# A change to a kernel

A Trainium2 kernel in raw Bass for eight cores. Each change is traced through the code before it is run; then its result is given, and at the end why.

## The inputs

From the reference program:

~~~python
kernel_name = 'mk_seq_postln_d1_jaxref_1024_821260'
def setup_inputs(seed: int = 0):
    np.random.seed(seed)
    _w = jnp.asarray
    def _L0_attn_setup():
        import jax, jax.numpy as jnp
        import numpy as np
        from math import sqrt
        DIM, RANK, NHEADS = (1024, 64, 16)
        B, T = (2, 2048)
        key = jax.random.key(seed)
        kx, kq, kk, kv = jax.random.split(key, 4)
        QK_a = sqrt(6.0 / (RANK + DIM))
        VO_a = sqrt(6.0 / (NHEADS * DIM + DIM))
        x = jax.random.normal(kx, (B, T, DIM), dtype=jnp.float32)
        Q = jax.random.uniform(kq, (NHEADS, RANK, DIM), jnp.float32, -QK_a, QK_a)
        K = jax.random.uniform(kk, (NHEADS, RANK, DIM), jnp.float32, -QK_a, QK_a)
        VO = jax.random.uniform(kv, (NHEADS, DIM, DIM), jnp.float32, -VO_a, VO_a)
        return {'x': x, 'Q': Q, 'K': K, 'VO': VO}
    _L0_attn_in = _L0_attn_setup()
    def _L0_ffn_setup():
        import jax, jax.numpy as jnp
        import numpy as np
        D_MODEL, D_FF, RANK = (1024, 4096, 256)
        B, S = (4, 4096)
        key = jax.random.key(seed)
        ks = jax.random.split(key, 7)
        return {'x': jax.random.normal(ks[0], (B, S, D_MODEL), dtype=jnp.float32), 'U1': jax.random.normal(ks[1], (D_MODEL, RANK), dtype=jnp.float32) * 0.02, 'V1': jax.random.normal(ks[2], (RANK, D_FF), dtype=jnp.float32) * 0.02, 'b1': jnp.zeros((D_FF,), dtype=jnp.float32), 'U2': jax.random.normal(ks[3], (D_FF, RANK), dtype=jnp.float32) * 0.02, 'V2': jax.random.normal(ks[4], (RANK, D_MODEL), dtype=jnp.float32) * 0.02, 'b2': jnp.zeros((D_MODEL,), dtype=jnp.float32)}
    _L0_ffn_in = _L0_ffn_setup()
    _d = {
        "L0_attn_x": _L0_attn_in["x"],
        "L0_attn_Q": _L0_attn_in["Q"],
        "L0_attn_K": _L0_attn_in["K"],
        "L0_attn_VO": _L0_attn_in["VO"],
        "L0_ffn_U1": _L0_ffn_in["U1"],
        "L0_ffn_V1": _L0_ffn_in["V1"],
        "L0_ffn_b1": _L0_ffn_in["b1"],
        "L0_ffn_U2": _L0_ffn_in["U2"],
        "L0_ffn_V2": _L0_ffn_in["V2"],
        "L0_ffn_b2": _L0_ffn_in["b2"],
    }
    _x0 = _d["L0_attn_x"]
    _d["L0_attn_x"] = jax.random.normal(jax.random.fold_in(jax.random.key(seed), 1), (4, 4096, 1024), dtype=_x0.dtype)
    del _x0
    return _d
~~~

## The kernel

This version passes the check below. Parts that the changes do not touch are left out, as marked.

~~~python
import contextlib
import numpy as np
import concourse.bass as bass
import concourse.mybir as mybir
from concourse.bass_utils import run_bass_kernel_spmd
F32 = mybir.dt.float32
BF = mybir.dt.bfloat16
ACT = mybir.ActivationFunctionType
ALU = mybir.AluOpType
D = 1024
T = 4096
TQ = 2048
NH = 16
R = 64
NB = 4
TB = 512
NTT = TB // 128
NUC = T // 128
NDC = D // 128
DFF = 4096
RK = 256
NFT = DFF // 128
EPS = 1e-5
QK_SCALE = 1.0 / 32.0
NM = NB * NH
NQ = 8 * NM
LEAD = 11
NST = 16
def build_nc():
    nc = bass.Bass("TRN2", target_bir_lowering=False)
    x = nc.dram_tensor("x", [T, D], F32, kind="ExternalInput").ap()
    q_in = nc.dram_tensor("q", [NH, R, D], F32, kind="ExternalInput").ap()
    k_in = nc.dram_tensor("k", [NH, R, D], F32, kind="ExternalInput").ap()
    vo_in = nc.dram_tensor("vo", [NH, D, D], F32, kind="ExternalInput").ap()
    u1_in = nc.dram_tensor("u1", [D, RK], F32, kind="ExternalInput").ap()
    v1_in = nc.dram_tensor("v1", [RK, DFF], F32, kind="ExternalInput").ap()
    b1_in = nc.dram_tensor("b1", [DFF], F32, kind="ExternalInput").ap()
    u2_in = nc.dram_tensor("u2", [DFF, RK], F32, kind="ExternalInput").ap()
    v2_in = nc.dram_tensor("v2", [RK, D], F32, kind="ExternalInput").ap()
    b2_in = nc.dram_tensor("b2", [D], F32, kind="ExternalInput").ap()
    xk_d = nc.dram_tensor("xk_d", [NH // 2, 2, 128, T // 2], BF, kind="Internal").ap()
    xq_d = nc.dram_tensor("xq_d", [NH // 2, 128, TQ], BF, kind="Internal").ap()
    h1_d = nc.dram_tensor("h1_d", [TQ, D], F32, kind="Internal").ap()
    hb_d = nc.dram_tensor("hb_d", [TQ, D], BF, kind="Internal").ap()
    y = nc.dram_tensor("y", [TQ, D], F32, kind="ExternalOutput").ap()
    sem = nc.alloc_semaphore
    with contextlib.ExitStack() as stA:
        x_tok = stA.enter_context(nc.sbuf_tensor("x_tok", [128, NUC * D], BF))
# ... lines 49 to 58 left out
        with contextlib.ExitStack() as stS:
            sb = lambda name, shape, dt: stS.enter_context(nc.sbuf_tensor(name, shape, dt))
# ... lines 61 to 66 left out
            pst = [stS.enter_context(nc.psum_tensor(f"pst{i}", [128, 1024], BF))
                   for i in range(2)]
            pp = [stS.enter_context(nc.psum_tensor(f"pp{i}", [128, 512], F32))
                  for i in range(4)]
            def tile_no(kind, i):
                if kind == "k":
                    return i
                if kind == "q":
                    return 12 + i
                return 8 + i if i < 4 else 16 + i
            def proj_no(kind, i, pr):
                n = 2 * i + (1 if kind == "q" else 0) if i < 4 else 4 + i
                return 8 * n + pr
# ... lines 80 to 95 left out
                def transpose_tile(n, src, col):
                    if n >= 2:
                        e.wait_ge(s_tpe, n - 1)
                    for dc in range(NDC):
                        tp = e.transpose(pst[n % 2].ap()[:, dc * 128:(dc + 1) * 128],
                                         src.ap()[:, col + dc * 128:col + (dc + 1) * 128],
                                         idn[:, :])
                        if dc == NDC - 1:
                            tp.then_inc(s_tp, 1)
                def x_tiles(i):
                    e.wait_ge(s_xld[i], 16)
                    for j in range(4):
                        transpose_tile(tile_no("x", 4 * i + j), x_tok, (4 * i + j) * D)
# ... lines 109 to 142 left out
            def scalar_s(e):
                def evict(n, dst, src):
                    e.wait_ge(s_tp, n + 1)
                    e.copy(dst, src).then_inc(s_tpe, 1)
                def x_evict(i):
                    if i >= 2:
                        e.wait_ge(s_pj, proj_no("q" if i - 2 < 4 else "k", i - 2, 7) + 1)
                    for j in range(4):
                        n = tile_no("x", 4 * i + j)
                        evict(n, xT[i % 2].ap().rearrange("p (dc t) -> p dc t", dc=NDC)[
                            :, :, j * 128:(j + 1) * 128],
                            pst[n % 2].ap().rearrange("p (dc t) -> p dc t", dc=NDC))
# ... lines 155 to 163 left out
            def vector_s(e):
                for i in range(8):
                    for kind in (["k", "q"] if i < 4 else ["k"]):
                        dst = xks[i % 2] if kind == "k" else xqs[i % 2]
                        for pr in range(8):
                            n = proj_no(kind, i, pr)
                            e.wait_ge(s_pj, n + 1)
                            if pr == 0 and i >= 2:
                                e.wait_ge((s_xks if kind == "k" else s_xqs)[i % 2],
                                          16 * (i // 2))
                            if kind == "k":
                                e.tensor_scalar_mul(dst.ap()[:, pr * 512:(pr + 1) * 512],
                                                    pp[n % 4].ap()[:, 0:512], QK_SCALE
                                                    ).then_inc(s_pje, 1)
                            else:
                                e.tensor_copy(dst.ap()[:, pr * 512:(pr + 1) * 512],
                                              pp[n % 4].ap()[:, 0:512]).then_inc(s_pje, 1)
# ... lines 181 to 210 left out
        s_Z = sem("s_Z")
        s_rz = sem("s_rz")
        s_tr = [sem("s_tr0"), sem("s_tr1")]
        s_attg = sem("s_attg")
        s_pTe = sem("s_pTe")
        s_vod = [sem("s_vod0"), sem("s_vod1")]
        s_vog = sem("s_vog")
        s_voe = sem("s_voe")
        s_xa = [sem(f"s_xa{tt}") for tt in range(NTT)]
        s_cst = sem("s_cst")
        s_bn1 = sem("s_bn1")
        s_ag1 = sem("s_ag1")
        s_eps1 = sem("s_eps1")
# ... lines 224 to 230 left out
        s_b2 = sem("s_b2")
        s_hT = [sem(f"s_hT{b}") for b in range(NB)]
        s_hrl = [sem("s_hrl0"), sem("s_hrl1")]
        s_hres = sem("s_hres")
# ... lines 235 to 239 left out
        s_q2e = sem("s_q2e")
        s_bn2 = sem("s_bn2")
        s_ag2 = sem("s_ag2")
        s_eps2 = sem("s_eps2")
        s_rs2 = sem("s_rs2")
        s_o = sem("s_o")
        s_y = [sem(f"s_y{b}") for b in range(NB)]
        with contextlib.ExitStack() as stH:
            sb = lambda name, shape, dt: stH.enter_context(nc.sbuf_tensor(name, shape, dt))
            ET = [sb("ET0", [128, NUC * TB], BF), sb("ET1", [128, NUC * TB], BF)]
            Es = [sb("Es0", [128, T], BF), sb("Es1", [128, T], BF)]
            xkh = [sb("xkh0", [128, T // 2], BF), sb("xkh1", [128, T // 2], BF)]
            xqh = [sb("xqh0", [128, TB], BF), sb("xqh1", [128, TB], BF)]
            vo_sb = sb("vo_sb", [128, 2 * NDC * 512], BF)
            pT = [sb("pT0", [128, NDC * TB], BF), sb("pT1", [128, NDC * TB], BF)]
            att = sb("att", [128, NTT * D], F32)
            nm = [sb("nm0", [128, NST], F32), sb("nm1", [128, NST], F32)]
            nM = sb("nM", [128, NST], F32)
            f0 = sb("f0", [128, NST], F32)
            z = [sb("z0", [128, NST], F32), sb("z1", [128, NST], F32)]
            Z = sb("Z", [128, NST], F32)
            rz = sb("rz", [128, NST], F32)
            h1b = sb("h1b", [128, D], BF)
            b1sb = sb("b1sb", [128, NFT], F32)
            bst = sb("bst", [128, 12], F32)
            mv = sb("mv", [128, 8], F32)
            rstd = sb("rstd", [128, 4], F32)
            negh = sb("negh", [128, 1], F32)
            U2sb = [Es[0], Es[1]]
            U1sb, V2sb = xkh[0], xkh[1]
            V1a = ET[0].ap()[:, 3 * 4096:4 * 4096]
            V1b = x_tok.ap()[:, 0:4096]
            hT = [ET[0].ap()[:, b * 4096:(b + 1) * 4096] for b in range(3)]
            hT.append(ET[1].ap()[:, 0:4096])
            h1b3 = ET[1].ap()[:, 4096:8192]
            hres = [x_tok.ap()[:, 4096:4096 + 8192].bitcast(F32),
                    x_tok.ap()[:, 12288:12288 + 8192].bitcast(F32)]
            b2row = x_tok.ap()[:, 20480:20480 + 2048].bitcast(F32)
            NHC = 6
            Hc = [x_tok.ap()[:, 22528 + 512 * i:22528 + 512 * (i + 1)] for i in range(NHC)]
            p1 = [x_tok.ap()[:, 25600 + 1024 * i:25600 + 1024 * (i + 1)] for i in range(2)]
            q2 = [x_tok.ap()[:, 27648 + 1024 * i:27648 + 1024 * (i + 1)] for i in range(2)]
            def res(b, tt):
                if b == 3:
                    return att.ap()[:, tt * D:(tt + 1) * D]
                return hres[b % 2][:, tt * D:(tt + 1) * D]
            def pv_no(kind, b, i):
                if kind == "u1":
                    return (0, 2, 4, 14)[b] + i
                return (6, 16, 24, 32)[b] + i
            ps_sc = stH.enter_context(nc.psum_tensor("ps_sc", [128, 2048], F32))
            pa = [stH.enter_context(nc.psum_tensor(f"pa{i}", [128, 512], F32))
                  for i in range(2)]
            pv = [stH.enter_context(nc.psum_tensor(f"pv{i}", [128, 512], F32))
                  for i in range(2)]
            def st(t, n):
                return t.ap()[:, n % NST:n % NST + 1]
            def es_half(n, half):
                return Es[n % 2].ap().rearrange("p (hf u) -> p hf u", hf=2)[
                    :, :, half * 1024:(half + 1) * 1024]
            sc_view = ps_sc.ap().rearrange("p (hf u) -> p hf u", hf=2)
            def ln1_normalise(e, b, tt):
                k = 4 * b + tt
                e.wait_ge(s_rs1, k + 1)
                a = att.ap()[:, tt * D:(tt + 1) * D]
                e.tensor_scalar(a, a, mv.ap()[:, 2 * tt:2 * tt + 1], rstd.ap()[:, tt:tt + 1],
                                ALU.subtract, ALU.mult).then_inc(s_h1, 1)
                e.wait_ge(s_h1, k + 1)
                if b < NB - 1:
                    if k >= 1:
                        e.wait_ge(s_hbst, 16 * k)
                    e.tensor_copy(h1b.ap()[:, :], a).then_inc(s_h1b, 1)
                else:
                    e.wait_ge(s_attg, 8 * NM)
                    e.tensor_copy(h1b3[:, tt * D:(tt + 1) * D], a).then_inc(s_h1b, 1)
            def tensor_a(e):
                def burst(q):
                    hd, tt, half = q // 8, (q % 8) // 2, q % 2
                    if q % 8 == 0:
                        e.wait_ge(s_hld[hd % 2], 64 * (hd // 2 + 1))
                    if q >= 1:
                        e.wait_ge(s_ex, q)
                    for c in range(2):
                        for hf in range(2):
                            r0 = 64 * hf
                            mm = e.matmul(
                                ps_sc.ap()[:, hf * 1024 + c * 512:hf * 1024 + c * 512 + 512],
                                xqh[hd % 2].ap()[r0:r0 + 64, tt * 128:(tt + 1) * 128],
                                xkh[hd % 2].ap()[r0:r0 + 64,
                                                 half * 1024 + c * 512:
                                                 half * 1024 + c * 512 + 512],
                                start=True, stop=True)
                            if c == 1:
                                mm.then_inc(s_sc, 1)
                def att_group(m, s):
# ... lines 335 to 340 left out
                    for uc in range(NUC):
                        mm = e.matmul(pa[gi % 2].ap()[:, 0:512],
                                      x_tok.ap()[:, uc * D + s * 128:uc * D + (s + 1) * 128],
                                      ET[m % 2].ap()[:, uc * 512:(uc + 1) * 512],
                                      start=(uc == 0), stop=(uc == NUC - 1))
                        if uc == NUC - 1:
                            mm.then_inc(s_attg, 1)
                def vo_group(m, s):
                    vi = 8 * m + s
                    tt, eh = s // 2, s % 2
                    if s == 0:
                        e.wait_ge(s_pTe, 8 * (m + 1))
                    if tt == 0:
                        e.wait_ge(s_vod[eh], 16 * (m + 1))
                    if vi >= 2:
                        e.wait_ge(s_voe, vi - 1)
                    for dc in range(NDC):
                        v0 = (eh * NDC + dc) * 512
                        mm = e.matmul(pv[vi % 2].ap()[:, 0:512],
                                      pT[m % 2].ap()[:, dc * 512 + tt * 128:
                                                     dc * 512 + (tt + 1) * 128],
                                      vo_sb.ap()[:, v0:v0 + 512],
                                      start=(dc == 0), stop=(dc == NDC - 1))
                        if dc == NDC - 1:
                            mm.then_inc(s_vog, 1)
                for q in range(LEAD):
                    burst(q)
                for m in range(NM + 1):
                    for s in range(8):
                        if m < NM:
                            att_group(m, s)
                        if m >= 1:
# ... lines 373 to 377 left out
            def tensor_ffn(e):
                def bank(n):
                    if n >= 2:
                        e.wait_ge(s_pve, n - 1)
                    else:
                        e.wait_ge(s_voe, 8 * NM - 1 + n)
                    return pv[n % 2].ap()[:, 0:512]
                def u1(b, rt):
                    if rt == 0:
                        e.wait_ge(s_hT[b], 64 if b == 3 else 16)
                        e.wait_ge(s_w[0], 16)
                    o = bank(pv_no("u1", b, rt))
                    for dc in range(NDC):
                        mm = e.matmul(o, U1sb.ap()[:, dc * RK + rt * 128:dc * RK + rt * 128 + 128],
                                      hT[b][:, dc * 512:(dc + 1) * 512],
                                      start=(dc == 0), stop=(dc == NDC - 1))
                        if dc == NDC - 1:
                            mm.then_inc(s_pvg, 1)
                def v1(F):
# ... lines 397 to 402 left out
                    if F >= 4:
                        e.wait_ge(s_gl, F - 3)
                    else:
                        e.wait_ge(s_ex, NQ)
                    w = V1a if ft < 16 else V1b
                    for rc in range(2):
                        c = rc * 2048 + (ft % 16) * 128
# ... lines 410 to 414 left out
                def u2(F):
                    b, ft = F // NFT, F % NFT
                    if ft == 0:
                        if b == 0:
                            e.wait_ge(s_w[3], 16)
                            e.wait_ge(s_w[4], 16)
                            e.wait_ge(s_pTe, 8 * NM)
                        else:
                            e.wait_ge(s_q2e, 2 * b)
# ... lines 424 to 429 left out
                def v2(b, i):
                    tt, dh = i // 2, i % 2
                    if i == 0:
                        e.wait_ge(s_q2e, 2 * (b + 1))
                        e.wait_ge(s_w[5], 16)
                    o = bank(pv_no("v2", b, i))
                    for r2 in range(2):
                        mm = e.matmul(o, q2[b % 2][:, r2 * 512 + tt * 128:r2 * 512 + tt * 128 + 128],
                                      V2sb.ap()[:, r2 * D + dh * 512:r2 * D + dh * 512 + 512],
                                      start=(r2 == 0), stop=(r2 == 1))
                        if r2 == 1:
                            mm.then_inc(s_pvg, 1)
# ... lines 442 to 445 left out
                for F in range(NB * NFT):
# ... lines 447 to 450 left out
                    if b < NB - 1 and ft in (4, 6):
                        u1(b + 1, (ft - 4) // 2)
                    if b >= 1 and ft >= 10 and ft % 2 == 0 and ft < 26:
                        v2(b - 1, (ft - 10) // 2)
                for i in range(8):
                    v2(NB - 1, i)
            def scalar_a(e):
                for q in range(NQ):
                    n, half = q // 2, q % 2
                    if half == 0:
                        if n >= 2:
                            e.wait_ge(s_tr[n % 2], 16 * (n // 2))
                        e.wait_ge(s_mx, q + 1)
                        bias = st(nm[0], n)
                    else:
                        e.wait_ge(s_nM, n + 1)
                        e.activation(st(f0, n), st(nm[0], n), ACT.Exp, bias=st(nM, n),
                                     scale=-1.0).then_inc(s_f, 1)
                        bias = st(nM, n)
                    e.activation(es_half(n, half), sc_view, ACT.Exp, bias=bias,
                                 accum_out=st(z[half], n)).then_inc(s_ex, 1)
                    if q >= LEAD:
                        m, s = (q - LEAD) // 8, (q - LEAD) % 8
                        turn = 8 * (m % NH) + s - 3
                        if m >= NH and 0 <= turn < 8:
                            b, tt = m // NH - 1, turn // 2
                            rows = slice(b * 512 + tt * 128, b * 512 + (tt + 1) * 128)
                            if turn % 2 == 0:
# ... lines 479 to 481 left out
                                e.dma_start(hb_d[rows, :], h1b.ap()[:, :]
                                            ).then_inc(s_hbst, 16)
                            else:
                                e.wait_ge(s_h1st, 16 * (4 * b + tt + 1))
                                nxt = slice((b + 1) * 512 + tt * 128, (b + 1) * 512 + (tt + 1) * 128)
                                e.dma_start(att.ap()[:, tt * D:(tt + 1) * D], x[nxt, :]
                                            ).then_inc(s_xa[tt], 16)
                e.wait_ge(s_b1, 16)
                e.wait_ge(s_attg, 8 * NM)
                for F in range(NB * NFT):
                    ft = F % NFT
                    e.wait_ge(s_hm, F + 1)
                    if F >= NHC:
                        e.wait_ge(s_u2, 2 * (F - NHC + 1))
                    e.activation(Hc[F % NHC], ps_sc.ap()[:, (F % 4) * 512:(F % 4) * 512 + 512],
                                 ACT.Gelu_apprx_tanh, bias=b1sb.ap()[:, ft:ft + 1]
                                 ).then_inc(s_gl, 1)
            def vector_a(e):
                def ln1_stats(b, tt, eh):
                    k = 4 * b + tt
                    e.wait_ge(s_voe, 8 * (NH * (b + 1) - 1) + 2 * tt + eh + 1)
                    e.bn_stats(bst.ap()[:, 6 * eh:6 * eh + 6],
                               att.ap()[:, tt * D + eh * 512:tt * D + eh * 512 + 512]
                               ).then_inc(s_bn1, 1)
                    if eh == 1:
                        e.wait_ge(s_bn1, 2 * (k + 1))
                        e.bn_aggr(mv.ap()[:, 2 * tt:2 * tt + 2], bst.ap()[:, 0:12]
                                  ).then_inc(s_ag1, 1)
                def ln1_norm(b, tt):
                    ln1_normalise(e, b, tt)
                def norm(n):
                    e.wait_ge(s_ex, 2 * n + 2)
                    e.scalar_tensor_tensor(st(Z, n), st(z[0], n), st(f0, n), st(z[1], n),
                                           ALU.mult, ALU.add).then_inc(s_Z, 1)
                    e.wait_ge(s_Z, n + 1)
                    e.reciprocal(st(rz, n), st(Z, n)).then_inc(s_rz, 1)
                def burst(q):
                    n, half = q // 2, q % 2
                    e.wait_ge(s_sc, 2 * (q + 1))
                    e.tensor_reduce(st(nm[half], n), ps_sc.ap()[:, :],
                                    axis=mybir.AxisListType.X, op=ALU.max, negate=True
                                    ).then_inc(s_mx, 1)
                    if half == 0:
                        if n >= 1:
                            norm(n - 1)
                    else:
                        e.wait_ge(s_mx, q + 1)
                        e.tensor_tensor(st(nM, n), st(nm[0], n), st(nm[1], n), ALU.min
                                        ).then_inc(s_nM, 1)
                        e.wait_ge(s_f, n + 1)
                        e.tensor_scalar(es_half(n, 0), es_half(n, 0), st(f0, n), None,
                                        ALU.mult).then_inc(s_rs, 1)
                        if q == NQ - 1:
                            norm(n)
                for q in range(LEAD):
                    burst(q)
                for m in range(NM + 1):
                    for s in range(8):
                        if m < NM:
                            gi = 8 * m + s
                            e.wait_ge(s_attg, gi + 1)
                            if m >= 2 and s == 0:
                                e.wait_ge(s_vog, 8 * (m - 1))
                            e.tensor_copy(pT[m % 2].ap()[:, s * 512:(s + 1) * 512],
                                          pa[gi % 2].ap()[:, 0:512]).then_inc(s_pTe, 1)
                        if m >= 1:
                            hv = m - 1
                            vi = 8 * hv + s
                            tt, eh = s // 2, s % 2
                            b, h = hv // NH, hv % NH
                            if h == 0 and b > 0 and s == 0:
                                ln1_norm(b - 1, 3)
                            e.wait_ge(s_vog, vi + 1)
                            if s == 0:
                                e.wait_ge(s_rz, 4 * (hv + 1))
                            a = att.ap()[:, tt * 1024 + eh * 512:tt * 1024 + eh * 512 + 512]
                            r = st(rz, 4 * hv + tt)
                            if h == 0 and eh == 0:
                                e.wait_ge(s_xa[tt], 16 * (b + 1))
                            elif h > 0:
                                e.wait_ge(s_voe, vi - 7)
                            e.scalar_tensor_tensor(a, pv[vi % 2].ap()[:, 0:512], r, a,
                                                   ALU.mult, ALU.add).then_inc(s_voe, 1)
                            if h == NH - 1:
                                ln1_stats(b, tt, eh)
                                if b < NB - 1 and eh == 0 and tt >= 1:
                                    ln1_norm(b, tt - 1)
                        q = 8 * m + s + LEAD
                        if q < NQ:
                            burst(q)
                vector_ffn(e)
            def vector_ffn(e):
                def u1_evict(b):
                    if b >= 2:
                        e.wait_ge(s_hm, NFT * (b - 1))
                    for rt in range(2):
                        n = pv_no("u1", b, rt)
                        e.wait_ge(s_pvg, n + 1)
                        e.tensor_copy(p1[b % 2][:, rt * 512:(rt + 1) * 512],
                                      pv[n % 2].ap()[:, 0:512]).then_inc(s_pve, 1)
                def q2_evict(b):
                    e.wait_ge(s_u2, 2 * NFT * (b + 1))
                    if b >= 2:
                        e.wait_ge(s_pvg, pv_no("v2", b - 2, 7) + 1)
                    for r2 in range(2):
                        e.tensor_copy(q2[b % 2][:, r2 * 512:(r2 + 1) * 512],
                                      pa[r2].ap()[:, 0:512]).then_inc(s_q2e, 1)
                def norm2(b, tt):
                    k = 4 * b + tt
                    e.wait_ge(s_rs2, k + 1)
                    r = res(b, tt)
                    e.tensor_scalar(r, r, mv.ap()[:, 2 * tt:2 * tt + 1], rstd.ap()[:, tt:tt + 1],
                                    ALU.subtract, ALU.mult).then_inc(s_o, 1)
                def v2_evict(b):
                    e.wait_ge(s_hres, 4 * (b + 1))
                    for i in range(8):
                        tt, dh = i // 2, i % 2
                        n = pv_no("v2", b, i)
                        k = 4 * b + tt
                        r = res(b, tt)[:, dh * 512:(dh + 1) * 512]
                        e.wait_ge(s_pvg, n + 1)
                        e.tensor_tensor(r, pv[n % 2].ap()[:, 0:512], r, ALU.add
                                        ).then_inc(s_pve, 1)
                        e.wait_ge(s_pve, n + 1)
                        e.bn_stats(bst.ap()[:, 6 * dh:6 * dh + 6], r).then_inc(s_bn2, 1)
                        if dh == 1:
                            e.wait_ge(s_bn2, 2 * (k + 1))
                            e.bn_aggr(mv.ap()[:, 2 * tt:2 * tt + 2], bst.ap()[:, 0:12]
                                      ).then_inc(s_ag2, 1)
                            if tt >= 1:
                                norm2(b, tt - 1)
                    norm2(b, 3)
                u1_evict(0)
                for tt in range(NTT):
                    ln1_normalise(e, NB - 1, tt)
                for b in range(NB):
                    if b >= 1:
                        q2_evict(b - 1)
                    if b < NB - 1:
                        u1_evict(b + 1)
                    if b >= 1:
                        v2_evict(b - 1)
                q2_evict(NB - 1)
                v2_evict(NB - 1)
            def sync_a(e):
                def load_head(hd):
                    b, h = hd // NH, hd % NH
                    pr, hh = h // 2, h % 2
                    if hd >= 2:
                        e.wait_ge(s_sc, 16 * (hd - 1))
                    for hf in range(2):
                        e.dma_start(xkh[hd % 2].ap()[hf * 64:hf * 64 + 64, :],
                                    xk_d[pr, hf, hh * 64:hh * 64 + 64, :]
                                    ).then_inc(s_hld[hd % 2], 16)
                        e.dma_start(xqh[hd % 2].ap()[hf * 64:hf * 64 + 64, :],
                                    xq_d[pr, hh * 64:hh * 64 + 64, b * 512:(b + 1) * 512]
                                    ).then_inc(s_hld[hd % 2], 16)
                load_head(0)
                load_head(1)
                for tt in range(NTT):
                    e.dma_start(att.ap()[:, tt * D:(tt + 1) * D], x[tt * 128:(tt + 1) * 128, :]
                                ).then_inc(s_xa[tt], 16)
                for hd in range(NM):
                    for tt in range(NTT):
                        n = 4 * hd + tt
                        if tt == 0 and hd >= 2:
                            e.wait_ge(s_attg, 8 * (hd - 1))
                        e.wait_ge(s_rs, n + 1)
                        e.wait_ge(s_ex, 2 * n + 2)
                        e.dma_start_transpose(
                            ET[hd % 2].ap().rearrange("p (uc t) -> p uc t", uc=NUC)[
                                :, :, tt * 128:(tt + 1) * 128],
                            Es[n % 2].ap()[:, :]).then_inc(s_tr[n % 2], 16)
                    if hd + 2 < NM:
                        load_head(hd + 2)
                e.wait_ge(s_attg, 8 * (NM - 1))
                for b in range(NB - 1):
                    e.wait_ge(s_hbst, 64 * (b + 1))
                    e.dma_start_transpose(hT[b].rearrange("p (dc t) -> p dc t", dc=NDC),
                                          hb_d[b * 512:(b + 1) * 512, :]).then_inc(s_hT[b], 16)
                e.wait_ge(s_attg, 8 * NM)
                def load_res(b):
                    e.dma_start(hres[b % 2].rearrange("p (tt d) -> p tt d", tt=NTT),
                                h1_d[b * 512:(b + 1) * 512, :].rearrange("(tt p) d -> p tt d", p=128)
                                ).then_inc(s_hrl[b % 2], 16)
                e.wait_ge(s_h1st, 64 * (NB - 1))
                load_res(0)
                load_res(1)
                for tt in range(NTT):
                    e.wait_ge(s_h1b, 4 * (NB - 1) + tt + 1)
                    e.dma_start_transpose(
                        hT[3].rearrange("p (dc t) -> p dc t", dc=NDC)[
                            :, :, tt * 128:(tt + 1) * 128],
                        h1b3[:, tt * D:(tt + 1) * D]).then_inc(s_hT[3], 16)
                for b in range(NB):
                    for tt in range(NTT):
                        e.wait_ge(s_o, 4 * b + tt + 1)
                        e.dma_start(y[b * 512 + tt * 128:b * 512 + (tt + 1) * 128, :], res(b, tt)
                                    ).then_inc(s_y[b], 16)
                    if b == 0:
                        e.wait_ge(s_y[0], 64)
                        load_res(2)
                for b in range(NB):
                    e.wait_ge(s_y[b], 64)
            def gpsimd_a(e):
                def root1(b, tt):
                    k = 4 * b + tt
                    e.wait_ge(s_ag1, k + 1)
                    r = rstd.ap()[:, tt:tt + 1]
                    e.tensor_scalar(r, mv.ap()[:, 2 * tt + 1:2 * tt + 2], EPS, None, ALU.add
                                    ).then_inc(s_eps1, 1)
                    e.wait_ge(s_eps1, k + 1)
                    e.tensor_tensor(r, r, negh.ap()[:, :], ALU.pow).then_inc(s_rs1, 1)
                def root2(b, tt):
                    k = 4 * b + tt
                    e.wait_ge(s_ag2, k + 1)
                    r = rstd.ap()[:, tt:tt + 1]
                    e.tensor_scalar(r, mv.ap()[:, 2 * tt + 1:2 * tt + 2], EPS, None, ALU.add
                                    ).then_inc(s_eps2, 1)
                    e.wait_ge(s_eps2, k + 1)
                    e.tensor_tensor(r, r, negh.ap()[:, :], ALU.pow).then_inc(s_rs2, 1)
                def add_b2(b):
                    if b < NB - 1:
                        e.wait_ge(s_hrl[b % 2], 16 * (b // 2 + 1))
                    for tt in range(NTT):
                        if b == NB - 1:
                            e.wait_ge(s_h1b, 4 * b + tt + 1)
                        e.tensor_tensor(res(b, tt), res(b, tt), b2row, ALU.add
                                        ).then_inc(s_hres, 1)
                e.memset(negh.ap()[:, :], -0.5).then_inc(s_cst, 1)
                e.wait_ge(s_cst, 1)
                e.dma_start(b1sb.ap(), b1_in.rearrange("(ft p) -> p ft", p=128),
                            allow_slow_non_contiguous=True).then_inc(s_b1, 16)
                for m in range(NM):
                    b = m // NH - 1
                    if m >= NH and m % NH == 0:
                        for tt in range(3):
                            root1(b, tt)
                    for eh in range(2):
                        if m >= 1:
                            e.wait_ge(s_vog, 8 * (m - 1) + 7 + eh)
                        e.dma_start(
                            vo_sb.ap()[:, eh * 4096:(eh + 1) * 4096].rearrange(
                                "p (dc e) -> p dc e", dc=NDC),
                            vo_in[m % NH, :, eh * 512:(eh + 1) * 512].rearrange(
                                "(dc p) e -> p dc e", p=128)).then_inc(s_vod[eh], 16)
                    if m >= NH and m % NH == 0:
                        root1(b, 3)
                e.wait_ge(s_sc, 2 * NQ)
                e.dma_start(U1sb.ap().rearrange("p (dc r) -> p dc r", dc=NDC),
                            u1_in.rearrange("(dc p) r -> p dc r", p=128)).then_inc(s_w[0], 16)
                e.dma_start(V2sb.ap().rearrange("p (rc d) -> p rc d", rc=2),
                            v2_in.rearrange("(rc p) d -> p rc d", p=128)).then_inc(s_w[5], 16)
                for k in range(2):
                    e.wait_ge(s_tr[k], 16 * 2 * NM)
                    e.dma_start(U2sb[k].ap().rearrange("p (fc r) -> p fc r", fc=16),
                                u2_in[k * 2048:(k + 1) * 2048, :].rearrange(
                                    "(fc p) r -> p fc r", p=128)).then_inc(s_w[3 + k], 16)
                e.wait_ge(s_attg, 8 * (NM - 1))
                e.dma_start(V1a.rearrange("p (rc f) -> p rc f", rc=2),
                            v1_in[:, 0:2048].rearrange("(rc p) f -> p rc f", p=128)
                            ).then_inc(s_w[1], 16)
                e.wait_ge(s_attg, 8 * NM)
                e.dma_start(V1b.rearrange("p (rc f) -> p rc f", rc=2),
                            v1_in[:, 2048:4096].rearrange("(rc p) f -> p rc f", p=128)
                            ).then_inc(s_w[2], 16)
                e.dma_start(b2row, b2_in.rearrange("(o d) -> o d", o=1).to_broadcast([128, D])
                            ).then_inc(s_b2, 16)
                for tt in range(NTT):
                    root1(NB - 1, tt)
                e.wait_ge(s_b2, 16)
                add_b2(0)
                add_b2(1)
                for tt in range(NTT):
                    root2(0, tt)
                add_b2(2)
                add_b2(3)
                for b in range(1, NB):
                    for tt in range(NTT):
                        root2(b, tt)
            with nc.Block() as blk:
# ... lines 763 to 766 left out
                blk.gpsimd(gpsimd_a)
    return nc
_cache = {}
def kernel(L0_attn_x, L0_attn_Q, L0_attn_K, L0_attn_VO,
           L0_ffn_U1, L0_ffn_V1, L0_ffn_b1, L0_ffn_U2, L0_ffn_V2, L0_ffn_b2):
    xs = np.ascontiguousarray(np.asarray(L0_attn_x, dtype=np.float32))
    Q = np.ascontiguousarray(np.asarray(L0_attn_Q, dtype=np.float32))
    K = np.ascontiguousarray(np.asarray(L0_attn_K, dtype=np.float32))
    VO = np.ascontiguousarray(np.asarray(L0_attn_VO, dtype=np.float32))
# ... lines 776 to 793 left out
    res = run_bass_kernel_spmd(nc, in_maps, core_ids=list(range(8)))
# ... lines 795 to 800 left out
~~~

## The check

Each version is built for the chip and then run in the instruction-level simulator with its race detector on. The run must end, and the outputs must be finite and agree with the reference within bounds. A version can fail by a data race, a semaphore race, a deadlock, NaN or inf, wrong values, a read of memory that it has not written, or a refusal by the build. The simulator fills memory that was never written with NaN and refuses most reads of bytes that still belong to an earlier tile.

## Change 1, to the kernel above

~~~diff
--- before.py
+++ after.py
@@ -214,6 +214,7 @@
         s_attg = sem("s_attg")
         s_pTe = sem("s_pTe")
         s_vod = [sem("s_vod0"), sem("s_vod1")]
+        s_vol = [sem("s_vol0"), sem("s_vol1")]
         s_vog = sem("s_vog")
         s_voe = sem("s_voe")
         s_xa = [sem(f"s_xa{tt}") for tt in range(NTT)]
@@ -243,6 +244,9 @@
         s_eps2 = sem("s_eps2")
         s_rs2 = sem("s_rs2")
         s_o = sem("s_o")
+        s_mr = sem("s_mr")
+        s_nmr = sem("s_nmr")
+        s_o3 = sem("s_o3")
         s_y = [sem(f"s_y{b}") for b in range(NB)]
         with contextlib.ExitStack() as stH:
             sb = lambda name, shape, dt: stH.enter_context(nc.sbuf_tensor(name, shape, dt))
@@ -250,7 +254,8 @@
             Es = [sb("Es0", [128, T], BF), sb("Es1", [128, T], BF)]
             xkh = [sb("xkh0", [128, T // 2], BF), sb("xkh1", [128, T // 2], BF)]
             xqh = [sb("xqh0", [128, TB], BF), sb("xqh1", [128, TB], BF)]
-            vo_sb = sb("vo_sb", [128, 2 * NDC * 512], BF)
+            vo_t = sb("vo_sb", [128, 2 * NDC * 512], BF)
+            vo_sb = vo_t.ap()
             pT = [sb("pT0", [128, NDC * TB], BF), sb("pT1", [128, NDC * TB], BF)]
             att = sb("att", [128, NTT * D], F32)
             nm = [sb("nm0", [128, NST], F32), sb("nm1", [128, NST], F32)]
@@ -261,17 +266,19 @@
             rz = sb("rz", [128, NST], F32)
             h1b = sb("h1b", [128, D], BF)
             b1sb = sb("b1sb", [128, NFT], F32)
-            bst = sb("bst", [128, 12], F32)
+            bst = sb("bst", [128, 24], F32)
             mv = sb("mv", [128, 8], F32)
             rstd = sb("rstd", [128, 4], F32)
             negh = sb("negh", [128, 1], F32)
+            nmr = sb("nmr", [128, 4], F32)
             U2sb = [Es[0], Es[1]]
             U1sb, V2sb = xkh[0], xkh[1]
-            V1a = ET[0].ap()[:, 3 * 4096:4 * 4096]
+            vo_last = ET[0].ap()[:, 0:8192]
+            hT = [ET[0].ap()[:, 8192:12288], ET[1].ap()[:, 0:4096],
+                  ET[1].ap()[:, 4096:8192], ET[1].ap()[:, 8192:12288]]
+            V1a = ET[0].ap()[:, 12288:16384]
             V1b = x_tok.ap()[:, 0:4096]
-            hT = [ET[0].ap()[:, b * 4096:(b + 1) * 4096] for b in range(3)]
-            hT.append(ET[1].ap()[:, 0:4096])
-            h1b3 = ET[1].ap()[:, 4096:8192]
+            h1b3 = ET[1].ap()[:, 12288:16384]
             hres = [x_tok.ap()[:, 4096:4096 + 8192].bitcast(F32),
                     x_tok.ap()[:, 12288:12288 + 8192].bitcast(F32)]
             b2row = x_tok.ap()[:, 20480:20480 + 2048].bitcast(F32)
@@ -279,6 +286,8 @@
             Hc = [x_tok.ap()[:, 22528 + 512 * i:22528 + 512 * (i + 1)] for i in range(NHC)]
             p1 = [x_tok.ap()[:, 25600 + 1024 * i:25600 + 1024 * (i + 1)] for i in range(2)]
             q2 = [x_tok.ap()[:, 27648 + 1024 * i:27648 + 1024 * (i + 1)] for i in range(2)]
+            def vo_step(m, s):
+                return (0, 1, 0, 1, 2, 3, 2, 3)[s], (0, 0, 1, 1, 1, 1, 0, 0)[s] ^ (m % 2)
             def res(b, tt):
                 if b == 3:
                     return att.ap()[:, tt * D:(tt + 1) * D]
@@ -347,11 +356,15 @@
                             mm.then_inc(s_attg, 1)
                 def vo_group(m, s):
                     vi = 8 * m + s
-                    tt, eh = s // 2, s % 2
+                    tt, eh = vo_step(m, s)
+                    w = vo_sb if m < NM - 1 else vo_last
                     if s == 0:
                         e.wait_ge(s_pTe, 8 * (m + 1))
-                    if tt == 0:
-                        e.wait_ge(s_vod[eh], 16 * (m + 1))
+                    if s in (0, 2):
+                        if m < NM - 1:
+                            e.wait_ge(s_vod[eh], 16 * (m + 1))
+                        else:
+                            e.wait_ge(s_vol[eh], 16)
                     if vi >= 2:
                         e.wait_ge(s_voe, vi - 1)
                     for dc in range(NDC):
@@ -359,7 +372,7 @@
                         mm = e.matmul(pv[vi % 2].ap()[:, 0:512],
                                       pT[m % 2].ap()[:, dc * 512 + tt * 128:
                                                      dc * 512 + (tt + 1) * 128],
-                                      vo_sb.ap()[:, v0:v0 + 512],
+                                      w[:, v0:v0 + 512],
                                       start=(dc == 0), stop=(dc == NDC - 1))
                         if dc == NDC - 1:
                             mm.then_inc(s_vog, 1)
@@ -496,16 +509,22 @@
                     e.activation(Hc[F % NHC], ps_sc.ap()[:, (F % 4) * 512:(F % 4) * 512 + 512],
                                  ACT.Gelu_apprx_tanh, bias=b1sb.ap()[:, ft:ft + 1]
                                  ).then_inc(s_gl, 1)
+                for tt in range(NTT):
+                    e.wait_ge(s_nmr, tt + 1)
+                    r = res(NB - 1, tt)
+                    e.activation(r, r, ACT.Identity, bias=nmr.ap()[:, tt:tt + 1],
+                                 scale=rstd.ap()[:, tt:tt + 1]).then_inc(s_o3, 1)
             def vector_a(e):
-                def ln1_stats(b, tt, eh):
-                    k = 4 * b + tt
-                    e.wait_ge(s_voe, 8 * (NH * (b + 1) - 1) + 2 * tt + eh + 1)
-                    e.bn_stats(bst.ap()[:, 6 * eh:6 * eh + 6],
+                def ln1_stats(b, s):
+                    tt, eh = vo_step(NH * (b + 1) - 1, s)
+                    b0 = 12 * (tt % 2)
+                    e.wait_ge(s_voe, 8 * (NH * (b + 1) - 1) + s + 1)
+                    e.bn_stats(bst.ap()[:, b0 + 6 * eh:b0 + 6 * eh + 6],
                                att.ap()[:, tt * D + eh * 512:tt * D + eh * 512 + 512]
                                ).then_inc(s_bn1, 1)
-                    if eh == 1:
-                        e.wait_ge(s_bn1, 2 * (k + 1))
-                        e.bn_aggr(mv.ap()[:, 2 * tt:2 * tt + 2], bst.ap()[:, 0:12]
+                    if s in (2, 3, 6, 7):
+                        e.wait_ge(s_bn1, 8 * b + s + 1)
+                        e.bn_aggr(mv.ap()[:, 2 * tt:2 * tt + 2], bst.ap()[:, b0:b0 + 12]
                                   ).then_inc(s_ag1, 1)
                 def ln1_norm(b, tt):
                     ln1_normalise(e, b, tt)
@@ -547,7 +566,7 @@
                         if m >= 1:
                             hv = m - 1
                             vi = 8 * hv + s
-                            tt, eh = s // 2, s % 2
+                            tt, eh = vo_step(hv, s)
                             b, h = hv // NH, hv % NH
                             if h == 0 and b > 0 and s == 0:
                                 ln1_norm(b - 1, 3)
@@ -556,16 +575,16 @@
                                 e.wait_ge(s_rz, 4 * (hv + 1))
                             a = att.ap()[:, tt * 1024 + eh * 512:tt * 1024 + eh * 512 + 512]
                             r = st(rz, 4 * hv + tt)
-                            if h == 0 and eh == 0:
+                            if h == 0:
                                 e.wait_ge(s_xa[tt], 16 * (b + 1))
-                            elif h > 0:
-                                e.wait_ge(s_voe, vi - 7)
+                            else:
+                                e.wait_ge(s_voe, 8 * (hv - 1) + (s ^ 2) + 1)
                             e.scalar_tensor_tensor(a, pv[vi % 2].ap()[:, 0:512], r, a,
                                                    ALU.mult, ALU.add).then_inc(s_voe, 1)
                             if h == NH - 1:
-                                ln1_stats(b, tt, eh)
-                                if b < NB - 1 and eh == 0 and tt >= 1:
-                                    ln1_norm(b, tt - 1)
+                                ln1_stats(b, s)
+                                if b < NB - 1 and s in (3, 4, 7):
+                                    ln1_norm(b, (3, 4, 7).index(s))
                         q = 8 * m + s + LEAD
                         if q < NQ:
                             burst(q)
@@ -603,14 +622,16 @@
                         e.tensor_tensor(r, pv[n % 2].ap()[:, 0:512], r, ALU.add
                                         ).then_inc(s_pve, 1)
                         e.wait_ge(s_pve, n + 1)
-                        e.bn_stats(bst.ap()[:, 6 * dh:6 * dh + 6], r).then_inc(s_bn2, 1)
+                        b0 = 12 * (tt % 2)
+                        e.bn_stats(bst.ap()[:, b0 + 6 * dh:b0 + 6 * dh + 6], r).then_inc(s_bn2, 1)
                         if dh == 1:
                             e.wait_ge(s_bn2, 2 * (k + 1))
-                            e.bn_aggr(mv.ap()[:, 2 * tt:2 * tt + 2], bst.ap()[:, 0:12]
+                            e.bn_aggr(mv.ap()[:, 2 * tt:2 * tt + 2], bst.ap()[:, b0:b0 + 12]
                                       ).then_inc(s_ag2, 1)
-                            if tt >= 1:
+                            if tt >= 1 and b < NB - 1:
                                 norm2(b, tt - 1)
-                    norm2(b, 3)
+                    if b < NB - 1:
+                        norm2(b, 3)
                 u1_evict(0)
                 for tt in range(NTT):
                     ln1_normalise(e, NB - 1, tt)
@@ -655,11 +676,14 @@
                     if hd + 2 < NM:
                         load_head(hd + 2)
                 e.wait_ge(s_attg, 8 * (NM - 1))
-                for b in range(NB - 1):
+                def load_hT(b):
                     e.wait_ge(s_hbst, 64 * (b + 1))
                     e.dma_start_transpose(hT[b].rearrange("p (dc t) -> p dc t", dc=NDC),
                                           hb_d[b * 512:(b + 1) * 512, :]).then_inc(s_hT[b], 16)
+                load_hT(0)
                 e.wait_ge(s_attg, 8 * NM)
+                load_hT(1)
+                load_hT(2)
                 def load_res(b):
                     e.dma_start(hres[b % 2].rearrange("p (tt d) -> p tt d", tt=NTT),
                                 h1_d[b * 512:(b + 1) * 512, :].rearrange("(tt p) d -> p tt d", p=128)
@@ -675,7 +699,10 @@
                         h1b3[:, tt * D:(tt + 1) * D]).then_inc(s_hT[3], 16)
                 for b in range(NB):
                     for tt in range(NTT):
-                        e.wait_ge(s_o, 4 * b + tt + 1)
+                        if b < NB - 1:
+                            e.wait_ge(s_o, 4 * b + tt + 1)
+                        else:
+                            e.wait_ge(s_o3, tt + 1)
                         e.dma_start(y[b * 512 + tt * 128:b * 512 + (tt + 1) * 128, :], res(b, tt)
                                     ).then_inc(s_y[b], 16)
                     if b == 0:
@@ -700,6 +727,13 @@
                                     ).then_inc(s_eps2, 1)
                     e.wait_ge(s_eps2, k + 1)
                     e.tensor_tensor(r, r, negh.ap()[:, :], ALU.pow).then_inc(s_rs2, 1)
+                    if b == NB - 1:
+                        e.wait_ge(s_rs2, k + 1)
+                        c = nmr.ap()[:, tt:tt + 1]
+                        e.tensor_tensor(c, mv.ap()[:, 2 * tt:2 * tt + 1], r, ALU.mult
+                                        ).then_inc(s_mr, 1)
+                        e.wait_ge(s_mr, tt + 1)
+                        e.tensor_scalar(c, c, -1.0, None, ALU.mult).then_inc(s_nmr, 1)
                 def add_b2(b):
                     if b < NB - 1:
                         e.wait_ge(s_hrl[b % 2], 16 * (b // 2 + 1))
@@ -712,20 +746,26 @@
                 e.wait_ge(s_cst, 1)
                 e.dma_start(b1sb.ap(), b1_in.rearrange("(ft p) -> p ft", p=128),
                             allow_slow_non_contiguous=True).then_inc(s_b1, 16)
-                for m in range(NM):
+                def load_vo(m, eh, w, done):
+                    e.dma_start(
+                        w[:, eh * 4096:(eh + 1) * 4096].rearrange("p (dc e) -> p dc e", dc=NDC),
+                        vo_in[m % NH, :, eh * 512:(eh + 1) * 512].rearrange(
+                            "(dc p) e -> p dc e", p=128)).then_inc(done[eh], 16)
+                load_vo(0, 0, vo_sb, s_vod)
+                load_vo(0, 1, vo_sb, s_vod)
+                for m in range(1, NM - 1):
                     b = m // NH - 1
-                    if m >= NH and m % NH == 0:
-                        for tt in range(3):
-                            root1(b, tt)
-                    for eh in range(2):
-                        if m >= 1:
-                            e.wait_ge(s_vog, 8 * (m - 1) + 7 + eh)
-                        e.dma_start(
-                            vo_sb.ap()[:, eh * 4096:(eh + 1) * 4096].rearrange(
-                                "p (dc e) -> p dc e", dc=NDC),
-                            vo_in[m % NH, :, eh * 512:(eh + 1) * 512].rearrange(
-                                "(dc p) e -> p dc e", p=128)).then_inc(s_vod[eh], 16)
-                    if m >= NH and m % NH == 0:
+                    ln = m >= NH and m % NH == 0
+                    if ln:
+                        root1(b, 0)
+                        root1(b, 1)
+                    e.wait_ge(s_vog, 8 * (m - 1) + 6)
+                    load_vo(m, m % 2, vo_sb, s_vod)
+                    if ln:
+                        root1(b, 2)
+                    e.wait_ge(s_vog, 8 * (m - 1) + 8)
+                    load_vo(m, 1 - m % 2, vo_sb, s_vod)
+                    if ln:
                         root1(b, 3)
                 e.wait_ge(s_sc, 2 * NQ)
                 e.dma_start(U1sb.ap().rearrange("p (dc r) -> p dc r", dc=NDC),
@@ -738,6 +778,8 @@
                                 u2_in[k * 2048:(k + 1) * 2048, :].rearrange(
                                     "(fc p) r -> p fc r", p=128)).then_inc(s_w[3 + k], 16)
                 e.wait_ge(s_attg, 8 * (NM - 1))
+                load_vo(NM - 1, 1, vo_last, s_vol)
+                load_vo(NM - 1, 0, vo_last, s_vol)
                 e.dma_start(V1a.rearrange("p (rc f) -> p rc f", rc=2),
                             v1_in[:, 0:2048].rearrange("(rc p) f -> p rc f", p=128)
                             ).then_inc(s_w[1], 16)
~~~

### Trace

1. Hunks in order.
 - New semaphores `s_vol[0..1]`, `s_mr`, `s_nmr`, `s_o3`.
 - `vo_sb` becomes an AP over tensor `vo_t`.
 - `bst` grows from 12 to 24 columns, and `nmr` [128,4] is new.
 - ET aliases: `vo_last` = ET0 0:8192; `hT` = ET0 8192:12288 and ET1 0:4096, 4096:8192, 8192:12288; V1a = ET0 12288:16384; `h1b3` = ET1 12288:16384.
 - `vo_step` gives a new (tt, eh) order, alternating with head parity.
 - `vo_group` uses that order, waits at s 0 and 2, and reads `vo_last` for m=63.
 - `scalar_a` gains four Identity activations for block 3.
 - `ln1_stats`, the accumulation loop and `v2_evict` follow the new order and the two `bst` halves; block 3 loses `norm2`.
 - `sync_a` splits the hT loads and waits on `s_o3` for block 3.
 - `root2` computes `nmr` for block 3.
 - The `gpsimd_a` VO loop is rewritten, and the last head loads into `vo_last`.

2. Space and names. Growth is 48 B for `bst` and 16 B for `nmr`. The printed stH tensors plus x_tok are 204 KiB (208896 B), plus small ones: 512+128+96+32+16+4+16 = 804 B, so 209700 B against about 212992 B. Lines 49 to 58 are left out, so this may not be the full total. Printed uses of `vo_sb` are all converted to AP slicing. `vo_step` stands in the scope enclosing the engine functions, so all can call it.

3. VO halves. For m even, `vo_step` gives (0,0),(1,0),(0,1),(1,1),(2,1),(3,1),(2,0),(3,0); for odd m eh is flipped. Every (tt, eh) pair appears once. Can load m overwrite a half still read by head m-1? Head m-1 reads eh = m%2 at s=2..5 only. The load waits `s_vog` ≥ 8(m-1)+6, which is s=5 complete. The other half is last read at s=7, and its load waits 8(m-1)+8. For m=1: eh=1 after 6, eh=0 after 8. For m=62: after 494 and 496. Closed, since the Trainium skill's TensorE page says matmuls complete in program order.

4. VO arrival. Head m starts with eh = m%2, waiting `s_vod[eh]` ≥ 16(m+1) at s=0, and the other half at s=2; s=4..7 reuse both. Each half gets one load per m in 0..62, so the counts match through 16·63. Two loads on one semaphore cannot be in flight together, because the next load waits for groups that waited for the previous one. m=63 waits `s_vol[1]` then `s_vol[0]` ≥ 16, one load each, in that order.

5. Does `vo_last` overlap live ET0 data? `s_attg` ≥ 504 means att groups for heads 0..62 are done; ET0's last reader is head 62, and head 63 uses ET1. hT[0] and V1a are disjoint from it, and nothing later writes ET0 0:8192. hT[1] and hT[2] now lie in ET1; their loads come after `e.wait_ge(s_attg, 8 * NM)`. hT[3] is also issued after that, and `h1b3` writes wait 512 on VectorE. The four ET1 quarters do not overlap. All transposes are still issued from the sync queue.

6. Could the last VO load be stuck behind gpsimd waits? Before it stand `s_sc` ≥ 1024, `s_tr` ≥ 2048 each, `s_attg` ≥ 504. The last burst is q=511 at 8m+s=500, so m=62, s=4. The transposes of head 63 need attg ≥ 496 plus exponentials of those bursts. None needs vo_group(63), which is issued in iteration 64. This closes.

7. Accumulation into att. For h>0 the wait is 8(hv-1)+(s^2)+1. Example: hv=1, s=0 is (0,1); in hv=0 that pair is s=2, and the wait is 3. hv=1, s=5 is (3,0); in hv=0 it is s=7, count 8. Correct. For h=0 both halves wait `s_xa[tt]` ≥ 16(b+1). `s_rz` at s=0 covers all four tt.

8. Does the earlier need for tt=3 deadlock the reload? At b=1, vector m=17 needs tt1 at s=1, tt2 at s=4, tt3 at s=5. Scalar reload turns 3, 5, 7 follow q of (16,6), (17,0), (17,2). Vector issues those bursts earlier than each need. Turn 6 at (17,1) depends on ln1_norm(0,3), done at vector (17,0). Lines 479 to 481 are left out, but this norm precedes that point.

9. LN1 chain. Head 15 is odd; tt0 completes at s=0,2, tt1 at 1,3, tt2 at 4,6, tt3 at 5,7. bn_aggr at s=2,3,6,7 waits `s_bn1` ≥ 8b+s+1, covering both statistics of its half. Without two halves tt1 would overwrite tt0; `b0 = 12 * (tt % 2)` separates them, and tt2's write follows tt0's aggr behind the `s_voe` wait in `ln1_stats`, which is met by a VectorE instruction issued after that aggr. `s_ag1` then counts tt 0,1,2,3, as root1 assumes.

10. Norms at s=3,4,7 for tt 0,1,2: root1(b,0) and root1(b,1) run before gpsimd waits for vog +6, and their aggregates come at s=2 and 3. root1(b,2) needs only vog +6 and the s=6 aggregate; ln1_norm(b,2) sits at s=7. root1(b,3) needs vog +8, and norm 3 is at the next head. `s_hbst` for tt1 needs 16: turn 0 at (16,3), before vector (16,4). For tt2, 32: turn 2 at (16,5), before s=7. For tt3, 48: turn 4 at (16,7), before (17,0). No cycle.

11. Block 3 output. gpsimd waits `s_ag2` ≥ k+1, then `s_rs2` ≥ k+1, writes mean·rstd into `nmr`, waits `s_mr`, negates, and raises `s_nmr`. Is att fully written when scalar reads it? bn_aggr waited `s_bn2` ≥ 2(k+1), so both adds and both bn_stats finished before `s_ag2`. Then Identity(rstd·r − mean·rstd) equals the removed subtract-multiply. Scale and bias are [128,1] SBUF operands, which the Trainium skill's ScalarE page allows. gpsimd touches only SBUF here.

12. What did removed norm2(3) protect? mv and rstd of block 3 are never overwritten afterwards. Vector's norm2(2,·) still waits before v2_evict(3) reuses mv. In `v2_evict`, bst halves alternate by tt, and reuse is behind `e.wait_ge(s_pve, n + 1)`, which is met by a VectorE instruction issued after the earlier bn_aggr. `s_o` reaches 12, and sync waits for it only up to 12; `s_o3` reaches 4 for rows of block 3. These stores follow the scalar increments.

13. hT(0) waits hbst 64, hT(1) 128, hT(2) 192, all reachable: block 2's last store falls in iteration 49. u1(b) waits `s_hT[b]` as before.

14. Weighing. No fault was found. The riskiest new access is the VO load into ET0 0:8192, closed by `e.wait_ge(s_attg, 8 * (NM - 1))` before it and the `s_vol` waits after it. The remaining doubt is in left-out lines and the space total. The forecast is a pass.

Verdict before the run: it passes the check (chance of passing: 88 in 100).

### Result

The version passed the check. It also gave the right result on a Trainium2 chip.

## Why change 1 passed

A near version failed with a semaphore race:

~~~text
SemaphoreRace: PE (I-25889) waits for semaphore $135 s_vod1 >= 1008, which can be met by Pool (I-36806) (incremented it to 1008) and also by Pool (I-36815) (incremented it to 1024): on hardware the wait may pass after either.
~~~

From that version to this one:

~~~diff
--- before.py
+++ after.py
@@ -215,4 +215,5 @@
         s_pTe = sem("s_pTe")
         s_vod = [sem("s_vod0"), sem("s_vod1")]
+        s_vol = [sem("s_vol0"), sem("s_vol1")]
         s_vog = sem("s_vog")
         s_voe = sem("s_voe")
@@ -361,5 +362,8 @@
                         e.wait_ge(s_pTe, 8 * (m + 1))
                     if s in (0, 2):
-                        e.wait_ge(s_vod[eh], 16 * (m + 1))
+                        if m < NM - 1:
+                            e.wait_ge(s_vod[eh], 16 * (m + 1))
+                        else:
+                            e.wait_ge(s_vol[eh], 16)
                     if vi >= 2:
                         e.wait_ge(s_voe, vi - 1)
@@ -743,11 +747,11 @@
                 e.dma_start(b1sb.ap(), b1_in.rearrange("(ft p) -> p ft", p=128),
                             allow_slow_non_contiguous=True).then_inc(s_b1, 16)
-                def load_vo(m, eh, w):
+                def load_vo(m, eh, w, done):
                     e.dma_start(
                         w[:, eh * 4096:(eh + 1) * 4096].rearrange("p (dc e) -> p dc e", dc=NDC),
                         vo_in[m % NH, :, eh * 512:(eh + 1) * 512].rearrange(
-                            "(dc p) e -> p dc e", p=128)).then_inc(s_vod[eh], 16)
-                load_vo(0, 0, vo_sb)
-                load_vo(0, 1, vo_sb)
+                            "(dc p) e -> p dc e", p=128)).then_inc(done[eh], 16)
+                load_vo(0, 0, vo_sb, s_vod)
+                load_vo(0, 1, vo_sb, s_vod)
                 for m in range(1, NM - 1):
                     b = m // NH - 1
@@ -757,9 +761,9 @@
                         root1(b, 1)
                     e.wait_ge(s_vog, 8 * (m - 1) + 6)
-                    load_vo(m, m % 2, vo_sb)
+                    load_vo(m, m % 2, vo_sb, s_vod)
                     if ln:
                         root1(b, 2)
                     e.wait_ge(s_vog, 8 * (m - 1) + 8)
-                    load_vo(m, 1 - m % 2, vo_sb)
+                    load_vo(m, 1 - m % 2, vo_sb, s_vod)
                     if ln:
                         root1(b, 3)
@@ -775,6 +779,6 @@
                                     "(fc p) r -> p fc r", p=128)).then_inc(s_w[3 + k], 16)
                 e.wait_ge(s_attg, 8 * (NM - 1))
-                load_vo(NM - 1, 1, vo_last)
-                load_vo(NM - 1, 0, vo_last)
+                load_vo(NM - 1, 1, vo_last, s_vol)
+                load_vo(NM - 1, 0, vo_last, s_vol)
                 e.dma_start(V1a.rearrange("p (rc f) -> p rc f", rc=2),
                             v1_in[:, 0:2048].rearrange("(rc p) f -> p rc f", p=128)
~~~

The most fragile place is the last head's VO weights. Load 63 goes to `vo_last` and, before its DMA, waits `e.wait_ge(s_attg, 8 * (NM - 1))` = 504, so it need not follow `vo_group(62, ...)`, which PE issues in iteration 63, after the head-62 attention groups.

In the near version that load still incremented `s_vod[eh]`. PE's head-62 wait is 16·63 = 1008; the message says `s_vod1 >= 1008` can be met by the increment to 1008 or by the one to 1024. By the counts, 1008 is load 62 and 1024 is load 63, on the same half. Nothing orders load 63's increment after that wait or after the increment to 1008.

Here load 63 increments `s_vol[eh]`, and PE waits `e.wait_ge(s_vol[eh], 16)`, which one DMA per half can meet. `s_vod` stops at 1008. Within the loop, load m waits `s_vog` at 8(m-1)+6 or +8, behind groups that already passed the earlier wait.

The deciding rule, which fits the message, is that a later increment of a semaphore must be ordered after any earlier wait that it could also meet, or after the increments that the wait counted. The Trainium skill's DMA page gives the hazard: two DMAs in flight on one semaphore can fill the count early. The near version on a chip: not run.

The trace in hindsight. The forecast was right. Step 4 decided it: `s_vod` loads of one half are never in flight together, counts end at 16·63 = 1008, and each `s_vol` semaphore has one load. Step 14 named the ET0 overwrite as the riskiest access; the near version's message concerns the semaphore, which step 4 had closed. Step 8 rested partly on left-out lines, which it said. The pass settles the space doubt of step 2 and the left-out store lines of step 8 for this build and run.

To carry over. When a prefetch is moved to a fresh buffer and so drops the wait on the old buffer's readers, check whether its completion semaphore is still shared with an earlier load whose wait may be pending.
